# Block-sparse linear and top-2 LoRA linear layers, each with residual layernorm

A Trainium2 kernel in raw Bass for eight cores, and a series of changes to it. Each change is traced through the code, then its result is given.

Each of eight cores holds 2048 tokens as four column blocks `tc` of a bf16 buffer `X`, and walks 256 `UNITS`, each of which is one 128-feature output tile for one block. For a unit the tensor engine accumulates 32 matmuls (plus a LoRA matmul in the second layer) into one of four `pm` banks, the vector engine adds bias and residual and keeps the sums `S1` and `S2`, and the scalar engine squares the result and, except in the last 64 units, spills it to DRAM. Layer 1 results are reloaded over `X` by `sync` and normalised in place; the first half of layer 2 is spilled to `udr` and reloaded into `stg`, the second half stays in `X`, and `final` writes the normalised output. `gpsimd` streams masks, weights and tokens with casting DMAs. Every cross-engine order, and most orders within the vector engine, are explicit semaphore counts such as `s_unit`, `s_evict`, `s_xres` and `s_fin`.

## The reference

~~~python
import numpy as np
import jax
import jax.numpy as jnp
def _softmax(x, axis=-1):
    return jax.nn.softmax(x, axis=axis)
def _gelu(x):
    return jax.nn.gelu(x, approximate=True)
def _silu(x):
    return jax.nn.silu(x)
def _sigmoid(x):
    return jax.nn.sigmoid(x)
def _layernorm(x, axis=-1, eps=1e-5):
    m = jnp.mean(x, axis=axis, keepdims=True)
    v = jnp.var(x, axis=axis, keepdims=True)
    return (x - m) / jnp.sqrt(v + eps)
def _scatter_add(tgt, idx, src, axis=0):
    return tgt.at[idx].add(src)
def _segment_sum(src, seg, n):
    return jax.ops.segment_sum(src, seg, n)
kernel_name = 'mk_seq_postln_d1_jaxref_4096_a33fb0'
def setup_inputs(seed: int = 0):
    np.random.seed(seed)
    _w = jnp.asarray
    def _L0_attn_setup():
        import jax, jax.numpy as jnp
        import numpy as np
        BH = 32
        BW = 32
        key = jax.random.key(seed)
        k1, k2, k3, k4 = jax.random.split(key, 4)
        B, S, K, N = (2, 2048, 4096, 4096)
        data = jax.random.normal(k1, (B, S, K), dtype=jnp.float32)
        weight = jax.random.normal(k2, (N, K), dtype=jnp.float32) * 0.02
        bias = jax.random.normal(k3, (N,), dtype=jnp.float32) * 0.02
        Nb, Kb = (N // BH, K // BW)
        block_on = jax.random.uniform(k4, (Nb, Kb)) < 0.3
        mask = jnp.repeat(jnp.repeat(block_on, BH, axis=0), BW, axis=1).astype(jnp.int32)
        return {'data': data, 'mask': mask, 'weight': weight, 'bias': bias}
    _L0_attn_in = _L0_attn_setup()
    def _L0_ffn_setup():
        import jax, jax.numpy as jnp
        import numpy as np
        E = 8
        R = 16
        TOP_K = 2
        SCALING = 32.0 / 16.0
        D_IN = 4096
        D_OUT = 4096
        key = jax.random.key(seed)
        ks = jax.random.split(key, 6)
        x = jax.random.normal(ks[0], (4, 2048, D_IN), jnp.float32)
        Wb = jax.random.normal(ks[1], (D_OUT, D_IN), jnp.float32) * 0.02
        bias = jax.random.normal(ks[2], (D_OUT,), jnp.float32) * 0.02
        Wr = jax.random.normal(ks[3], (E, D_IN), jnp.float32) * 0.01
        A = jax.random.normal(ks[4], (E, R, D_IN), jnp.float32) * (1.0 / np.sqrt(D_IN))
        Bm = jax.random.normal(ks[5], (E, D_OUT, R), jnp.float32) * 0.01
        return {'x': x, 'Wb': Wb, 'bias': bias, 'Wr': Wr, 'A': A, 'Bm': Bm}
    _L0_ffn_in = _L0_ffn_setup()
    _d = {
        "L0_attn_data": _L0_attn_in["data"],
        "L0_attn_mask": _L0_attn_in["mask"],
        "L0_attn_weight": _L0_attn_in["weight"],
        "L0_attn_bias": _L0_attn_in["bias"],
        "L0_ffn_Wb": _L0_ffn_in["Wb"],
        "L0_ffn_bias": _L0_ffn_in["bias"],
        "L0_ffn_Wr": _L0_ffn_in["Wr"],
        "L0_ffn_A": _L0_ffn_in["A"],
        "L0_ffn_Bm": _L0_ffn_in["Bm"],
    }
    _x0 = _d["L0_attn_data"]
    _d["L0_attn_data"] = jax.random.normal(jax.random.fold_in(jax.random.key(seed), 1), (4, 4096, 4096), dtype=_x0.dtype)
    del _x0
    return _d
def reference(L0_attn_data, L0_attn_mask, L0_attn_weight, L0_attn_bias, L0_ffn_Wb, L0_ffn_bias, L0_ffn_Wr, L0_ffn_A, L0_ffn_Bm):
    def _L0_attn_ref(data, mask, weight, bias):
        import jax, jax.numpy as jnp
        import numpy as np
        BH = 32
        BW = 32
        N, K = weight.shape
        Nb, Kb = (N // BH, K // BW)
        bm = mask.reshape(Nb, BH, Kb, BW).sum(axis=(1, 3)) > 0
        wb = weight.reshape(Nb, BH, Kb, BW) * bm[:, None, :, None].astype(weight.dtype)
        w = wb.reshape(N, K)
        out = jnp.einsum('bsk,nk->bsn', data, w) + bias
        return out
    def _L0_ffn_ref(x, Wb, bias, Wr, A, Bm):
        import jax, jax.numpy as jnp
        import numpy as np
        E = 8
        R = 16
        TOP_K = 2
        SCALING = 32.0 / 16.0
        D_IN = 4096
        D_OUT = 4096
        xf = x.reshape(-1, x.shape[-1])
        T = xf.shape[0]
        logits = xf @ Wr.T
        probs = jax.nn.softmax(logits, axis=-1)
        topk_p, topk_i = jax.lax.top_k(probs, TOP_K)
        topk_p = topk_p / jnp.sum(topk_p, axis=-1, keepdims=True)
        w = jnp.zeros((T, E), xf.dtype).at[jnp.arange(T)[:, None], topk_i].add(topk_p)
        h = jnp.einsum('ti,eri->ter', xf, A)
        lora = jnp.einsum('ter,te,eor->to', h, w, Bm) * SCALING
        base = xf @ Wb.T + bias
        out = (base + lora).reshape(*x.shape[:-1], D_OUT)
        return out
    x = L0_attn_data
    x = _layernorm(x + _L0_attn_ref(x, L0_attn_mask, L0_attn_weight, L0_attn_bias), axis=-1)
    x = _layernorm(x + _L0_ffn_ref(x, L0_ffn_Wb, L0_ffn_bias, L0_ffn_Wr, L0_ffn_A, L0_ffn_Bm), axis=-1)
    return x
~~~

## The kernel

This version passes the check below.

~~~python
import contextlib
import numpy as np
import ml_dtypes
import concourse.bass as bass
import concourse.mybir as mybir
from concourse.bass_utils import run_bass_kernel_spmd
F32 = mybir.dt.float32
BF16 = mybir.dt.bfloat16
I32 = mybir.dt.int32
AX = mybir.AxisListType.X
ALU = mybir.AluOpType
AF = mybir.ActivationFunctionType
BF = ml_dtypes.bfloat16
D = 4096
KT = D // 128
T = 2048
TW = 512
NTC = T // TW
E = 8
R = 16
ER = E * R
EPS = 1e-5
NCORES = 8
NW = 4
WT = KT + 1
NB = 4
NST = 4
NXR = 4
NSQ = 2
NO = 4
GRP = 4
def make_units():
    u = [(0, n, tc) for tc in range(4) for n in range(GRP)]
    u += [(0, n, tc) for n in range(GRP, KT - GRP) for tc in range(4)]
    u += [(0, n, tc) for tc in range(4) for n in range(KT - GRP, KT)]
    u += [(1, n, tc) for tc in (0, 1) for n in range(GRP)]
    u += [(1, n, tc) for n in range(GRP, KT) for tc in (0, 1)]
    u += [(2, n, tc) for n in range(KT - GRP) for tc in (2, 3)]
    u += [(2, n, tc) for tc in (2, 3) for n in range(KT - GRP, KT)]
    return u
UNITS = make_units()
NO_OF = {u: i + 1 for i, u in enumerate(UNITS)}
L1_UNITS = 128
L2A_END = 192
NUNITS = len(UNITS)
def tile_no(ph, n):
    return ph * KT + n
LAST_OF_TILE = {}
for _i, (_ph, _n, _tc) in enumerate(UNITS):
    LAST_OF_TILE[tile_no(_ph, _n)] = _i + 1
def build_program():
    nc = bass.Bass("TRN2", target_bir_lowering=False,
                   dynamic_dma_scratch_size=8192)
    def dram_in(name, shape, dt=F32):
        return nc.dram_tensor(name, shape, dt, kind="ExternalInput").ap()
    xk = dram_in("xk", [NTC, 8, 128, 4 * TW])
    xr = dram_in("xr", [KT, NTC, 128, TW])
    mask = dram_in("mask", [KT, 128, 4096], I32)
    w0 = dram_in("w0", [KT, 128, KT * 128])
    wb = dram_in("wb", [KT, 128, WT * 128])
    ba = dram_in("ba", [128, KT])
    bf_ = dram_in("bf", [128, KT])
    wr = dram_in("wr", [128, KT * E])
    am = dram_in("am", [128, KT * ER])
    out = nc.dram_tensor("out", [NTC, KT, 128, TW], F32,
                         kind="ExternalOutput").ap()
    rdr = nc.dram_tensor("rdr", [NTC, KT, 128, TW], BF16, kind="Internal").ap()
    udr = nc.dram_tensor("udr", [2, KT, 128, TW], BF16, kind="Internal").ap()
    identc = nc.inline_tensor(np.eye(128, dtype=BF), name="identc").ap()
    onesc = nc.inline_tensor(np.ones((128, 128), dtype=np.float32),
                             name="onesc").ap()
    selm = np.zeros((128, E), dtype=np.float32)
    for j in range(4):
        selm[32 * j:32 * j + E] = np.eye(E, dtype=np.float32)
    selc = nc.inline_tensor(selm, name="selc").ap()
    with contextlib.ExitStack() as st:
        sem = lambda name: st.enter_context(nc.semaphore(name))
        sbuf = lambda name, shape, dt: st.enter_context(
            nc.sbuf_tensor(name, shape, dt))
        psum = lambda name: st.enter_context(
            nc.psum_tensor(name, [128, 512], F32))
        X = sbuf("X", [128, NTC * KT * TW], BF16)
        wt = [sbuf(f"wt{i}", [128, WT * 128], BF16) for i in range(NW)]
        ovA = sbuf("ovA", [128, 4096], BF16)
        ovB = sbuf("ovB", [128, 4096], BF16)
        mstg = [ovA[:, i * 2048:(i + 1) * 2048] for i in range(2)]
        at = ovA[:, :]
        ostg = [ovA[:, i * 1024:(i + 1) * 1024].bitcast(F32) for i in range(NO)]
        xres = [ovB[:, i * 1024:(i + 1) * 1024].bitcast(F32)
                for i in range(NXR)]
        g_t = ovB[:, 0:2048]
        wx = ovB[:, 2048:2560]
        wnx = ovB[:, 2560:3072]
        stg = [sbuf(f"stg{i}", [128, TW], BF16) for i in range(NST)]
        S1 = sbuf("S1", [128, T], F32)
        S2 = sbuf("S2", [128, T], F32)
        sq = [sbuf(f"sq{i}", [128, TW], F32) for i in range(NSQ)]
        tmp = sbuf("tmp", [128, 2 * TW], F32)
        rstd = sbuf("rstd", [128, TW], F32)
        nmr = sbuf("nmr", [128, TW], F32)
        lgT = sbuf("lgT", [128, TW], F32)
        ident = sbuf("ident", [128, 128], BF16)
        onesf = sbuf("onesf", [128, 128], F32)
        sel = sbuf("sel", [128, E], F32)
        bat = sbuf("bat", [128, KT], F32)
        bft = sbuf("bft", [128, KT], F32)
        wrt = sbuf("wrt", [128, KT * E + 24], BF16)
        bs = sbuf("bs", [128, 4], F32)
        q = sbuf("q", [128, 4], F32)
        m1 = sbuf("m1", [128, 4], F32)
        dlt = sbuf("dlt", [128, 4 * E], F32)
        exr = sbuf("exr", [128, 4 * E], F32)
        lm = sbuf("lm", [128, 4 * E], F32)
        m2 = sbuf("m2", [128, 4], F32)
        msk = sbuf("msk", [128, 4 * E], F32)
        wv = sbuf("wv", [128, 4 * E], F32)
        smr = sbuf("smr", [128, 4], F32)
        rsr = sbuf("rsr", [128, 4], F32)
        wn = sbuf("wn", [128, 4 * E], BF16)
        pm = [psum(f"pm{i}") for i in range(NB)]
        ph_ = psum("ph")
        plog = psum("plog")
        pstA = psum("pstA")
        pstB = psum("pstB")
        def xt(tc, kt):
            o = (tc * KT + kt) * TW
            return X[:, o:o + TW]
        def xpiece(tc, p):
            o = (tc * KT + 4 * p) * TW
            return X[:, o:o + 4 * TW]
        s_x = [[sem(f"s_x{tc}_{p}") for p in range(8)] for tc in range(NTC)]
        s_r = [[sem(f"s_r{tc}_{p}") for p in range(8)] for tc in range(NTC)]
        s_w = [sem(f"s_w{i}") for i in range(NW)]
        s_mask = [sem(f"s_mask{i}") for i in range(2)]
        s_xres = [sem(f"s_xres{i}") for i in range(NXR)]
        s_spill = [sem(f"s_spill{i}") for i in range(NST)]
        s_urel = [sem(f"s_urel{i}") for i in range(NST)]
        s_out = [sem(f"s_out{i}") for i in range(NO)]
        s_at = sem("s_at")
        s_wr = sem("s_wr")
        s_const = [sem(f"s_const{i}") for i in range(5)]
        s_zero = sem("s_zero")
        s_mred = sem("s_mred")
        s_wm = sem("s_wm")
        s_unit = sem("s_unit")
        s_evict = sem("s_evict")
        s_s1 = sem("s_s1")
        s_sq = sem("s_sq")
        s_s2 = sem("s_s2")
        s_st = sem("s_st")
        s_var = sem("s_var")
        s_ln = sem("s_ln")
        s_rstd = sem("s_rstd")
        s_x1 = sem("s_x1")
        s_h = sem("s_h")
        s_lg = sem("s_lg")
        s_lgc = sem("s_lgc")
        s_tok = sem("s_tok")
        s_dlt = sem("s_dlt")
        s_exp = sem("s_exp")
        s_wn = sem("s_wn")
        s_wexp = sem("s_wexp")
        s_wx = sem("s_wx")
        s_g = sem("s_g")
        s_fin = sem("s_fin")
        s_v = sem("s_v")
        block = st.enter_context(nc.Block())
        @block.gpsimd
        def _(g):
            def load_mask(n):
                for h in range(2):
                    k = 2 * n + h
                    if k >= 2:
                        g.wait_ge(s_mred, k - 1)
                    g.dma_start(mstg[h], mask[n, :, h * 2048:(h + 1) * 2048]
                                ).then_inc(s_mask[h], 16)
            def load_w(ph, n):
                i = tile_no(ph, n)
                if i >= NW:
                    g.wait_ge(s_unit, LAST_OF_TILE[i - NW])
                if ph == 0:
                    g.dma_start(wt[i % NW][:, 0:KT * 128], w0[n, :, :]
                                ).then_inc(s_w[i % NW], 16)
                else:
                    g.dma_start(wt[i % NW][:, :], wb[n, :, :]
                                ).then_inc(s_w[i % NW], 16)
            def load_x(tc, p):
                g.dma_start(xpiece(tc, p), xk[tc, p, :, :]
                            ).then_inc(s_x[tc][p], 16)
            load_mask(0)
            load_w(0, 0)
            for p in range(8):
                load_x(0, p)
            load_mask(1)
            load_w(0, 1)
            for p in range(4):
                load_x(1, p)
            load_mask(2)
            load_w(0, 2)
            for p in range(4, 8):
                load_x(1, p)
            load_mask(3)
            load_w(0, 3)
            for tc in (2, 3):
                for p in range(8):
                    load_x(tc, p)
            for n in range(GRP, KT):
                load_mask(n)
                load_w(0, n)
            g.wait_ge(s_mred, 2 * KT)
            g.dma_start(at, am).then_inc(s_at, 16)
            g.wait_ge(s_zero, 1)
            g.dma_start(wrt[:, 0:KT * E], wr).then_inc(s_wr, 16)
            for ph in (1, 2):
                for n in range(KT):
                    load_w(ph, n)
        @block.sync
        def _(sy):
            sy.dma_start(bat[:, :], ba).then_inc(s_const[0], 16)
            sy.dma_start(bft[:, :], bf_).then_inc(s_const[1], 16)
            sy.dma_start(ident[:, :], identc).then_inc(s_const[2], 16)
            sy.dma_start(onesf[:, :], onesc).then_inc(s_const[3], 16)
            sy.dma_start(sel[:, :], selc).then_inc(s_const[4], 16)
            def reload(tc):
                sy.wait_ge(s_unit, NO_OF[(0, KT - 1, tc)])
                for p in range(8):
                    for kt in range(4 * p, 4 * p + 4):
                        i = NO_OF[(0, kt, tc)] - 1
                        sy.wait_ge(s_spill[i % NST], 16 * (i // NST + 1))
                    sy.dma_start(
                        xpiece(tc, p).rearrange("p (k t) -> p k t", t=TW),
                        rdr[tc, 4 * p:4 * p + 4, :, :].transpose([1, 0, 2])
                    ).then_inc(s_r[tc][p], 16)
            for i in range(L1_UNITS):
                _ph, n, tc = UNITS[i]
                if i >= NXR:
                    sy.wait_ge(s_evict, i - NXR + 1)
                sy.dma_start(xres[i % NXR], xr[n, tc, :, :]
                             ).then_inc(s_xres[i % NXR], 16)
                for c in range(3):
                    if i + 1 - NXR == NO_OF[(0, KT - 1, c)]:
                        reload(c)
            reload(3)
            for k in range(64 + 64):
                if k < 64:
                    i = NO_OF[(1, k % KT, k // KT)] - 1
                    sy.wait_ge(s_spill[i % NST], 16 * (i // NST + 1))
                    if k >= NST:
                        sy.wait_ge(s_fin, k - NST + 1)
                    else:
                        sy.wait_ge(s_spill[k % NST], 16 * (L2A_END // NST))
                        sy.wait_ge(s_s1, L2A_END)
                        sy.wait_ge(s_sq, L2A_END)
                    sy.dma_start(stg[k % NST][:, :], udr[k // KT, k % KT, :, :]
                                 ).then_inc(s_urel[k % NST], 16)
                if k >= NST:
                    j = k - NST
                    sy.wait_ge(s_fin, j + 1)
                    sy.dma_start(out[j // KT, j % KT, :, :], ostg[j % NO]
                                 ).then_inc(s_out[j % NO], 16)
            for j in range(124, 128):
                sy.wait_ge(s_fin, j + 1)
                sy.dma_start(out[j // KT, j % KT, :, :], ostg[j % NO]
                             ).then_inc(s_out[j % NO], 16)
            for s in s_out:
                sy.wait_ge(s, 16 * 128 // NO)
        @block.tensor
        def _(t):
            def stats(k, tc):
                t.wait_ge(s_s1, NO_OF[(0, KT - 1, tc)] if k < 4 else
                          NO_OF[(1 if tc < 2 else 2, KT - 1, tc)])
                t.wait_ge(s_s2, NO_OF[(0, KT - 1, tc)] if k < 4 else
                          NO_OF[(1 if tc < 2 else 2, KT - 1, tc)])
                if k == 0:
                    t.wait_ge(s_const[3], 16)
                else:
                    t.wait_ge(s_var, k)
                t.matmul(pstA[:, :], onesf[:, :], S1[:, tc * TW:(tc + 1) * TW],
                         start=True, stop=True)
                t.matmul(pstB[:, :], onesf[:, :], S2[:, tc * TW:(tc + 1) * TW],
                         start=True, stop=True).then_inc(s_st, 1)
            def low_rank(tc):
                if tc == 0:
                    t.wait_ge(s_at, 16)
                    t.wait_ge(s_wr, 16)
                else:
                    t.wait_ge(s_g, tc)
                for kt in range(KT):
                    if kt % 2 == 0:
                        t.wait_ge(s_x1, tc * 16 + kt // 2 + 1)
                    mm = t.matmul(ph_[:, :], at[:, kt * ER:(kt + 1) * ER],
                                  xt(tc, kt), start=(kt == 0),
                                  stop=(kt == KT - 1))
                mm.then_inc(s_h, 1)
                for kt in range(KT):
                    j = kt % 4
                    mm = t.matmul(plog[32 * j:32 * j + 32, :],
                                  wrt[:, kt * E:kt * E + 32], xt(tc, kt),
                                  start=(kt < 4), stop=(kt >= KT - 4))
                mm.then_inc(s_lg, 1)
            def by_token(tc):
                if tc == 0:
                    t.wait_ge(s_const[4], 16)
                t.wait_ge(s_lgc, tc + 1)
                for b in range(4):
                    mm = t.matmul(pstA[:, b * E:(b + 1) * E],
                                  lgT[:, b * 128:(b + 1) * 128], sel[:, :],
                                  start=True, stop=True)
                mm.then_inc(s_tok, 1)
            def expand(tc):
                if tc == 0:
                    t.wait_ge(s_const[2], 16)
                t.wait_ge(s_wn, tc + 1)
                for b in range(4):
                    mm = t.matmul(plog[:, b * 128:(b + 1) * 128],
                                  wnx[:, b * ER:(b + 1) * ER], ident[:, :],
                                  start=True, stop=True)
                mm.then_inc(s_wexp, 1)
            for i, (ph, n, tc) in enumerate(UNITS):
                slot = tile_no(ph, n) % NW
                w = wt[slot]
                first = ph > 0 and n == 0
                if ph == 1 and n == 0:
                    low_rank(tc)
                if (ph, n, tc) == (2, 0, 2):
                    low_rank(2)
                    t.wait_ge(s_lgc, 3)
                if (ph, n, tc) == (2, 0, 3):
                    low_rank(3)
                if ph == 0:
                    t.wait_ge(s_wm, n + 1)
                else:
                    t.wait_ge(s_w[slot], 16 * (tile_no(ph, n) // NW + 1))
                if i >= NB:
                    t.wait_ge(s_evict, i - NB + 1)
                bank = pm[i % NB]
                for kt in range(KT):
                    if ph == 0 and n == 0 and kt % 4 == 0:
                        t.wait_ge(s_x[tc][kt // 4], 16)
                    mm = t.matmul(bank[:, :], w[:, kt * 128:(kt + 1) * 128],
                                  xt(tc, kt), start=(kt == 0),
                                  stop=(ph == 0 and kt == KT - 1))
                    if first and kt == 5:
                        by_token(tc)
                    if first and kt == 28:
                        expand(tc)
                if ph > 0:
                    if first:
                        t.wait_ge(s_g, tc + 1)
                    mm = t.matmul(bank[:, :], w[:, KT * 128:(KT + 1) * 128],
                                  g_t[:, tc * TW:(tc + 1) * TW],
                                  start=False, stop=True)
                mm.then_inc(s_unit, 1)
                no = i + 1
                if no == 117:
                    stats(0, 0)
                if no == 122:
                    stats(1, 1)
                if no == 135:
                    stats(2, 2)
                if no == 144:
                    stats(3, 3)
                if no == 195:
                    stats(4, 0)
                if no == 212:
                    stats(5, 1)
                if no == 253:
                    stats(6, 2)
            stats(7, 3)
        @block.vector
        def _(v):
            vn = [0]
            def step(inst):
                inst.then_inc(s_v, 1)
                vn[0] += 1
                v.wait_ge(s_v, vn[0])
            def mask_tile(n):
                for h in range(2):
                    v.wait_ge(s_mask[h], 16 * (n + 1))
                    v.tensor_reduce(
                        bs[:, 2 * h:2 * h + 2].unsqueeze(2),
                        mstg[h].rearrange("p (b e) -> p b e", e=1024),
                        AX, ALU.add).then_inc(s_mred, 1)
                v.wait_ge(s_mred, 2 * n + 2)
                step(v.tensor_scalar(q[:, :], bs[:, :], 0.0, None, ALU.is_gt))
                slot = n % NW
                v.wait_ge(s_w[slot], 16 * (n // NW + 1))
                w = wt[slot][:, 0:KT * 128].rearrange("p (k m) -> p k m", m=128)
                for b in range(4):
                    wsl = w[:, :, b * 32:(b + 1) * 32]
                    mm = v.tensor_scalar(wsl, wsl, q[:, b:b + 1], None, ALU.mult)
                    if b < 3:
                        mm.then_inc(s_v, 1)
                        vn[0] += 1
                    else:
                        v.wait_ge(s_v, vn[0])
                        mm.then_inc(s_wm, 1)
            def evict(i):
                ph, n, tc = UNITS[i]
                bank = pm[i % NB]
                v.wait_ge(s_unit, i + 1)
                if ph == 2:
                    dst = xt(tc - 2, n)
                else:
                    dst = stg[i % NST][:, :]
                    if i >= NST:
                        v.wait_ge(s_s1, i - NST + 1)
                        v.wait_ge(s_sq, i - NST + 1)
                        v.wait_ge(s_spill[i % NST], 16 * (i // NST))
                if ph == 0:
                    v.wait_ge(s_xres[i % NXR], 16 * (i // NXR + 1))
                    v.scalar_tensor_tensor(
                        dst, bank[:, :], bat[:, n:n + 1], xres[i % NXR],
                        ALU.add, ALU.add).then_inc(s_evict, 1)
                else:
                    v.scalar_tensor_tensor(
                        dst, bank[:, :], bft[:, n:n + 1], xt(tc, n),
                        ALU.add, ALU.add).then_inc(s_evict, 1)
                sl = slice(tc * TW, (tc + 1) * TW)
                v.wait_ge(s_evict, i + 1)
                v.wait_ge(s_s1, i)
                if n == 0:
                    v.tensor_copy(S1[:, sl], dst).then_inc(s_s1, 1)
                else:
                    v.tensor_tensor(S1[:, sl], S1[:, sl], dst,
                                    ALU.add).then_inc(s_s1, 1)
                v.wait_ge(s_sq, i + 1)
                v.wait_ge(s_s2, i)
                if n == 0:
                    v.tensor_copy(S2[:, sl], sq[i % NSQ][:, :]
                                  ).then_inc(s_s2, 1)
                else:
                    v.tensor_tensor(S2[:, sl], S2[:, sl], sq[i % NSQ][:, :],
                                    ALU.add).then_inc(s_s2, 1)
            def moments(k):
                v.wait_ge(s_st, k + 1)
                if k > 4:
                    v.wait_ge(s_fin, (k - 4) * KT)
                step(v.tensor_scalar(nmr[:, :], pstA[:, :], 1.0 / D, None,
                                     ALU.mult))
                step(v.tensor_tensor(tmp[:, 0:TW], nmr[:, :], nmr[:, :],
                                     ALU.mult))
                step(v.scalar_tensor_tensor(rstd[:, :], pstB[:, :], 1.0 / D,
                                            tmp[:, 0:TW], ALU.mult,
                                            ALU.subtract))
                v.tensor_scalar(rstd[:, :], rstd[:, :], 0.0, EPS,
                                ALU.max, ALU.add).then_inc(s_var, 1)
                v.wait_ge(s_rstd, k + 1)
                step(v.tensor_tensor(nmr[:, :], nmr[:, :], rstd[:, :],
                                     ALU.mult))
            def normalise(tc, p):
                if p % 2 == 0:
                    v.wait_ge(s_r[tc][p // 2], 16)
                o = (tc * KT + 2 * p) * TW
                xs = X[:, o:o + 2 * TW].rearrange("p (k t) -> p k t", t=TW)
                ts = tmp[:, :].rearrange("p (k t) -> p k t", t=TW)
                step(v.tensor_tensor(
                    ts, xs,
                    rstd[:, :].unsqueeze(1).broadcast_to([128, 2, TW]),
                    ALU.mult))
                v.tensor_tensor(
                    xs, ts, nmr[:, :].unsqueeze(1).broadcast_to([128, 2, TW]),
                    ALU.subtract).then_inc(s_x1, 1)
                v.wait_ge(s_x1, tc * 16 + p + 1)
            def copy_logits(tc):
                v.wait_ge(s_lg, tc + 1)
                if tc:
                    v.wait_ge(s_tok, tc)
                v.tensor_copy(lgT[:, :], plog[:, :]).then_inc(s_lgc, 1)
            def route(tc):
                v.wait_ge(s_tok, tc + 1)
                lg = pstA[:, 0:4 * E].rearrange("p (b e) -> p b e", e=E)
                d3 = dlt[:, :].rearrange("p (b e) -> p b e", e=E)
                lm3 = lm[:, :].rearrange("p (b e) -> p b e", e=E)
                wv3 = wv[:, :].rearrange("p (b e) -> p b e", e=E)
                wide = lambda a: a[:, :].unsqueeze(2).broadcast_to([128, 4, E])
                step(v.reduce_max(m1[:, :].unsqueeze(2), lg, axis=AX))
                v.tensor_tensor(d3, lg, wide(m1), ALU.subtract
                                ).then_inc(s_dlt, 1)
                v.wait_ge(s_dlt, tc + 1)
                step(v.tensor_scalar(lm[:, :], dlt[:, :], 0.0, -1e30,
                                     ALU.is_ge, ALU.mult))
                step(v.tensor_tensor(lm[:, :], lm[:, :], dlt[:, :], ALU.add))
                step(v.reduce_max(m2[:, :].unsqueeze(2), lm3, axis=AX))
                step(v.tensor_tensor(
                    msk[:, :].rearrange("p (b e) -> p b e", e=E), d3, wide(m2),
                    ALU.is_ge))
                v.wait_ge(s_exp, tc + 1)
                step(v.tensor_tensor(wv[:, :], exr[:, :], msk[:, :], ALU.mult))
                step(v.reduce_sum(smr[:, :].unsqueeze(2), wv3, axis=AX))
                step(v.reciprocal(rsr[:, :], smr[:, :]))
                step(v.scalar_tensor_tensor(
                    wn[:, :].rearrange("p (b e) -> p b e", e=E), wv3, 2.0,
                    wide(rsr), ALU.mult, ALU.mult))
                if tc:
                    v.wait_ge(s_wexp, tc)
                v.tensor_copy(
                    wnx.rearrange("p (c r) -> p c r", r=R),
                    wn[:, :].unsqueeze(2).broadcast_to([128, 4 * E, R])
                ).then_inc(s_wn, 1)
            def weigh(tc):
                v.wait_ge(s_wx, tc + 1)
                v.wait_ge(s_h, tc + 1)
                v.tensor_tensor(g_t[:, tc * TW:(tc + 1) * TW], ph_[:, :], wx,
                                ALU.mult).then_inc(s_g, 1)
            def final(j):
                tc, n = j // KT, j % KT
                if tc < 2:
                    v.wait_ge(s_urel[j % NST], 16 * (j // NST + 1))
                    src = stg[j % NST][:, :]
                else:
                    src = xt(tc - 2, n)
                if j == 0:
                    v.wait_ge(s_h, 4)
                if j >= NO:
                    v.wait_ge(s_out[j % NO], 16 * (j // NO))
                step(v.tensor_tensor(ostg[j % NO], src, rstd[:, :], ALU.mult))
                v.tensor_tensor(ostg[j % NO], ostg[j % NO], nmr[:, :],
                                ALU.subtract).then_inc(s_fin, 1)
            v.memset(wrt[:, KT * E:KT * E + 24], 0.0).then_inc(s_zero, 1)
            v.wait_ge(s_const[0], 16)
            v.wait_ge(s_const[1], 16)
            fin = 0
            for i, (ph, n, tc) in enumerate(UNITS):
                no = i + 1
                if ph == 0 and tc == 0 and n < GRP:
                    mask_tile(n)
                if ph > 0 and n == 0:
                    if ph == 1 and tc == 0:
                        normalise(1, 14)
                        normalise(1, 15)
                    copy_logits(tc)
                    route(tc)
                    weigh(tc)
                evict(i)
                if no <= 4 * (KT - GRP) - 2 and no >= 14 and (no + 2) % 4 == 0 \
                        and (no + 2) // 4 < KT - GRP:
                    mask_tile((no + 2) // 4)
                if no in (108, 110, 112, 114):
                    mask_tile(KT - GRP + (no - 108) // 2)
                if no == 117:
                    moments(0)
                if 118 <= no <= 123:
                    for p in range(3 * (no - 118), min(16, 3 * (no - 117))):
                        normalise(0, p)
                if no == 123:
                    moments(1)
                if 124 <= no <= 128:
                    for p in range(3 * (no - 124), min(14, 3 * (no - 123))):
                        normalise(1, p)
                if no == 135:
                    moments(2)
                if 136 <= no <= 143:
                    normalise(2, 2 * (no - 136))
                    normalise(2, 2 * (no - 136) + 1)
                if no == 144:
                    moments(3)
                if 145 <= no <= 152:
                    normalise(3, 2 * (no - 145))
                    normalise(3, 2 * (no - 145) + 1)
                if no == 195:
                    moments(4)
                if no == 212:
                    moments(5)
                if 196 <= no <= 211 or 213 <= no <= 228:
                    final(fin)
                    final(fin + 1)
                    fin += 2
                if no == 253:
                    moments(6)
                if 254 <= no <= 255:
                    for _ in range(4):
                        final(fin)
                        fin += 1
            while fin < 96:
                final(fin)
                fin += 1
            moments(7)
            while fin < 128:
                final(fin)
                fin += 1
        @block.scalar
        def _(sc):
            from concourse.hw_specs import get_activation_tables
            for idx, (nm, funcs) in enumerate(
                    get_activation_tables(nc.m.arch).items()):
                if nm == "natural_log_exp_and_others":
                    sc.add_instruction(mybir.InstLoadActFuncSet(
                        name=nc.get_next_instruction_name(),
                        act_func_set_id=idx, ins=[], outs=[]))
                    break
            def deviation(k):
                sc.wait_ge(s_var, k + 1)
                sc.activation(rstd[:, :], rstd[:, :], AF.Ln).then_inc(s_ln, 1)
                sc.wait_ge(s_ln, k + 1)
                sc.activation(rstd[:, :], rstd[:, :], AF.Exp, scale=-0.5
                              ).then_inc(s_rstd, 1)
            def exponentials(tc):
                sc.wait_ge(s_dlt, tc + 1)
                sc.activation(exr[:, :], dlt[:, :], AF.Exp).then_inc(s_exp, 1)
                sc.wait_ge(s_wexp, tc + 1)
                if tc:
                    sc.wait_ge(s_g, tc)
                sc.activation(wx, plog[:, :], AF.Copy).then_inc(s_wx, 1)
            for i, (ph, n, tc) in enumerate(UNITS):
                no = i + 1
                if ph > 0 and n == 0:
                    exponentials(tc)
                src = xt(tc - 2, n) if ph == 2 else stg[i % NST][:, :]
                sc.wait_ge(s_evict, no)
                if i >= NSQ:
                    sc.wait_ge(s_s2, i - NSQ + 1)
                sc.activation(sq[i % NSQ][:, :], src, AF.Square
                              ).then_inc(s_sq, 1)
                if ph == 0:
                    sc.dma_start(rdr[tc, n, :, :], src
                                 ).then_inc(s_spill[i % NST], 16)
                if ph == 1:
                    sc.dma_start(udr[tc, n, :, :], src
                                 ).then_inc(s_spill[i % NST], 16)
                if no in (117, 123, 135, 144, 195, 212, 253):
                    deviation((117, 123, 135, 144, 195, 212, 253).index(no))
            deviation(7)
    return nc
def kernel(L0_attn_data, L0_attn_mask, L0_attn_weight, L0_attn_bias,
           L0_ffn_Wb, L0_ffn_bias, L0_ffn_Wr, L0_ffn_A, L0_ffn_Bm):
    f32 = lambda a: np.asarray(a, dtype=np.float32)
    cont = np.ascontiguousarray
    x = f32(L0_attn_data).reshape(NCORES, NTC, TW, D)
    w0 = f32(L0_attn_weight).reshape(KT, 128, 128, 32).transpose(0, 2, 3, 1)
    mask = np.asarray(L0_attn_mask, dtype=np.int32).reshape(
        KT, 4, 32, 128, 32).transpose(0, 3, 1, 2, 4)
    wb = f32(L0_ffn_Wb).reshape(KT, 128, KT, 128).transpose(0, 3, 2, 1)
    bm = f32(L0_ffn_Bm).reshape(E, KT, 128, R).transpose(1, 0, 3, 2)
    wb = np.concatenate([wb, bm.reshape(KT, ER, 1, 128)], axis=2)
    common = {
        "mask": cont(mask.reshape(KT, 128, 4096)),
        "w0": cont(w0.reshape(KT, 128, KT * 128)),
        "wb": cont(wb.reshape(KT, 128, WT * 128)),
        "ba": cont(f32(L0_attn_bias).reshape(KT, 128).T),
        "bf": cont(f32(L0_ffn_bias).reshape(KT, 128).T),
        "wr": cont(f32(L0_ffn_Wr).reshape(E, KT, 128).transpose(2, 1, 0)
                   .reshape(128, KT * E)),
        "am": cont(f32(L0_ffn_A).reshape(ER, KT, 128).transpose(2, 1, 0)
                   .reshape(128, KT * ER)),
    }
    in_maps = []
    for c in range(NCORES):
        m = dict(common)
        xc = x[c]
        m["xk"] = cont(xc.reshape(NTC, TW, 128, 8, 4).transpose(0, 3, 2, 4, 1)
                       .reshape(NTC, 8, 128, 4 * TW))
        m["xr"] = cont(xc.reshape(NTC, TW, KT, 128).transpose(2, 0, 3, 1))
        in_maps.append(m)
    nc = build_program()
    res = run_bass_kernel_spmd(nc, in_maps, core_ids=list(range(NCORES)))
    shards = [np.asarray(r["out"]).transpose(0, 3, 1, 2).reshape(T, D)
              for r in res.results]
    full = np.concatenate(shards, axis=0)
    return full.reshape(L0_attn_data.shape[0], L0_attn_data.shape[1], D)
~~~

## The check

Each version is built for the chip and then run in the instruction-level simulator with its race detector on. The run must end, and the outputs must be finite and agree with the reference within bounds. A version can fail by a data race (a PSUM bank conflict among them), a semaphore race, a deadlock, NaN or inf, wrong values, a read of memory that it has not written, or a refusal by the build. The simulator fills memory that was never written with NaN and refuses most reads of bytes that still belong to an earlier tile.

## Change 1, to the kernel above

~~~diff
--- before.py
+++ after.py
@@ -54,7 +54,6 @@
     def dram_in(name, shape, dt=F32):
         return nc.dram_tensor(name, shape, dt, kind="ExternalInput").ap()
     xk = dram_in("xk", [NTC, 8, 128, 4 * TW])
-    xr = dram_in("xr", [KT, NTC, 128, TW])
     mask = dram_in("mask", [KT, 128, 4096], I32)
     w0 = dram_in("w0", [KT, 128, KT * 128])
     wb = dram_in("wb", [KT, 128, WT * 128])
@@ -86,8 +85,7 @@
         mstg = [ovA[:, i * 2048:(i + 1) * 2048] for i in range(2)]
         at = ovA[:, :]
         ostg = [ovA[:, i * 1024:(i + 1) * 1024].bitcast(F32) for i in range(NO)]
-        xres = [ovB[:, i * 1024:(i + 1) * 1024].bitcast(F32)
-                for i in range(NXR)]
+        xres = [ovB[:, i * TW:(i + 1) * TW] for i in range(NXR)]
         g_t = ovB[:, 0:2048]
         wx = ovB[:, 2048:2560]
         wnx = ovB[:, 2560:3072]
@@ -222,7 +220,7 @@
             sy.dma_start(onesf[:, :], onesc).then_inc(s_const[3], 16)
             sy.dma_start(sel[:, :], selc).then_inc(s_const[4], 16)
             def reload(tc):
-                sy.wait_ge(s_unit, NO_OF[(0, KT - 1, tc)])
+                sy.wait_ge(s_evict, NO_OF[(0, KT - 1, tc)])
                 for p in range(8):
                     for kt in range(4 * p, 4 * p + 4):
                         i = NO_OF[(0, kt, tc)] - 1
@@ -235,8 +233,16 @@
                 _ph, n, tc = UNITS[i]
                 if i >= NXR:
                     sy.wait_ge(s_evict, i - NXR + 1)
-                sy.dma_start(xres[i % NXR], xr[n, tc, :, :]
-                             ).then_inc(s_xres[i % NXR], 16)
+                if i % GRP == 0 and i < NTC * GRP:
+                    for p in range(8):
+                        sy.wait_ge(s_x[tc][p], 16)
+                o = tc * KT * TW
+                for b in range(4):
+                    sy.dma_start(
+                        xres[i % NXR][32 * b:32 * b + 32, :],
+                        X[4 * n + b:4 * n + b + 1, o:o + KT * TW].rearrange(
+                            "p (k t) -> p k t", t=TW)
+                    ).then_inc(s_xres[i % NXR], 16)
                 for c in range(3):
                     if i + 1 - NXR == NO_OF[(0, KT - 1, c)]:
                         reload(c)
@@ -408,7 +414,7 @@
                         v.wait_ge(s_sq, i - NST + 1)
                         v.wait_ge(s_spill[i % NST], 16 * (i // NST))
                 if ph == 0:
-                    v.wait_ge(s_xres[i % NXR], 16 * (i // NXR + 1))
+                    v.wait_ge(s_xres[i % NXR], 64 * (i // NXR + 1))
                     v.scalar_tensor_tensor(
                         dst, bank[:, :], bat[:, n:n + 1], xres[i % NXR],
                         ALU.add, ALU.add).then_inc(s_evict, 1)
@@ -650,7 +656,6 @@
         xc = x[c]
         m["xk"] = cont(xc.reshape(NTC, TW, 128, 8, 4).transpose(0, 3, 2, 4, 1)
                        .reshape(NTC, 8, 128, 4 * TW))
-        m["xr"] = cont(xc.reshape(NTC, TW, KT, 128).transpose(2, 0, 3, 1))
         in_maps.append(m)
     nc = build_program()
     res = run_bass_kernel_spmd(nc, in_maps, core_ids=list(range(NCORES)))
~~~

The residual operand is now copied from the bf16 `X` into a bf16 `xres` by four on-chip DMAs per unit, replacing the `xr` input, and `reload` waits on `s_evict`. Two things are to be checked: whether row `4 * n + b` of `X` holds the features of partitions `32 * b` onward in tile `n`, and whether `X` stays loaded and unoverwritten for every such read.

`xk` comes from `xc.reshape(NTC, TW, 128, 8, 4).transpose(0, 3, 2, 4, 1)`, so partition p of `X` at index kt holds feature 32p + kt. Partition q of tile `n` needs feature 128n + q. With q = 32b + k this is 32(4n + b) + k, which is row `4 * n + b` at index k. The source is 32 runs of 512 bf16 inside that one partition, and the target is 32 partitions of 512 bf16, so each run meets its partition without a cast.

At i = 0, 4, 8 and 12, the first units of tc 0 to 3, `sync` waits for all eight `s_x[tc][p]`. The loads of tc 2 and 3 need `s_mred` at 6, which `mask_tile(2)` reaches during tc 0. Four copies add 64 per unit, `evict` waits for the whole 64, and unit i's copies wait for `s_evict` at i - 3, the eviction of unit i - 4 from the same slot, so a slot never mixes two units.

`X` is first overwritten by `reload(tc)`, behind `s_evict` at 116, 120, 124 or 128. Every eviction counted there waited for its copies and for `s_unit`. Evictions up to 128 and the `normalise` calls between them use copies and reloads issued before `reload(3)`, so that wait ends.

Verdict: it passes the check.

Result: the version passed the check.

## Change 2, to the kernel above

~~~diff
--- before.py
+++ after.py
@@ -222,7 +222,7 @@
             sy.dma_start(onesf[:, :], onesc).then_inc(s_const[3], 16)
             sy.dma_start(sel[:, :], selc).then_inc(s_const[4], 16)
             def reload(tc):
-                sy.wait_ge(s_unit, NO_OF[(0, KT - 1, tc)])
+                sy.wait_ge(s_evict, NO_OF[(0, KT - 1, tc)])
                 for p in range(8):
                     for kt in range(4 * p, 4 * p + 4):
                         i = NO_OF[(0, kt, tc)] - 1
~~~

In `reload`, the opening wait moves from `s_unit` to `s_evict` with the same count. Two things are to be checked: whether `s_evict` at that count implies that every matmul reading the original `X` of `tc` has finished, and whether the vector engine can reach that count without anything that `sync` issues only after the wait.

`NO_OF[(0, KT - 1, tc)]` is 116, 120, 124 and 128 for the four blocks, the last unit of each block in layer 1. `evict(i)` runs `v.wait_ge(s_unit, i + 1)` before the instruction that increments `s_evict`, and matmuls complete in program order. In this phase only matmuls read the original `X`; the residual comes from `xr` and the scalar engine reads `stg`. The new count therefore implies that all reads of the original block are over.

For c = 0 to 2, `reload(c)` is called at i = 119, 123 and 127, after the loop's own `s_evict` wait for `i - NXR + 1`, which is the same number, so nothing new blocks.

`reload(3)` needs 128 where the loop has seen 124. Evictions 125 to 128 use residuals issued at i = 124 to 127, matmuls that wait for `s_evict` up to 124, and spills by the scalar engine. The calls `normalise(1, 0)` to `normalise(1, 11)` before the last of them need `reload(1)`, issued at i = 123. `normalise(2, ...)` starts only after unit 136, so the vector engine reaches 128 and the wait ends.

Verdict: it passes the check.

Result: the version passed the check.

## Change 3, on top of change 1

~~~diff
--- before.py
+++ after.py
@@ -220,7 +220,7 @@
             sy.dma_start(onesf[:, :], onesc).then_inc(s_const[3], 16)
             sy.dma_start(sel[:, :], selc).then_inc(s_const[4], 16)
             def reload(tc):
-                sy.wait_ge(s_evict, NO_OF[(0, KT - 1, tc)])
+                sy.wait_ge(s_unit, NO_OF[(0, KT - 1, tc)])
                 for p in range(8):
                     for kt in range(4 * p, 4 * p + 4):
                         i = NO_OF[(0, kt, tc)] - 1
~~~

The opening wait of `reload` goes from `s_evict` back to `s_unit`, while `xres` is still filled by DMAs that read `X`. Two things are to be checked: whether for `reload(0)` to `reload(2)` the loop's own `s_evict` wait covers every `xres` read of that `tc`, and whether before `reload(3)` writes `X` the `xres` copies of the last units have finished reading it.

Inside the loop `reload(c)` is called at i = 119, 123 and 127, after the loop's wait for `s_evict` at 116, 120 and 124. Those are the numbers of the last layer 1 units of tc 0, 1 and 2. Each eviction first waited for `64 * (i // NXR + 1)` on its slot, so all copies out of those blocks have landed. The first three reloads are covered.

`reload(3)` follows the loop, whose last `s_evict` wait was for 124. The copies issued at i = 124 to 127 read rows 112 to 127 of `X` over all of block 3, and before its first write into that block `sync` waits for none of them. `s_unit` at 128 counts matmuls, and their highest `s_evict` wait is 124. For p = 0 the `s_spill` waits concern units 12 to 15. `sync` then writes `xpiece(3, 0)` on all 128 partitions, row 112 included, while unit 124's first copy into `xres[0]` may still be reading that row.

Both DMAs are on the `sync` queue, but the Trainium skill's DMA page says that nothing orders DMAs across the 16 engines, over which the copy splits its 32 runs and the reload its 128 partitions. The write of `X` races with the read.

Verdict: it fails with a data race.

Result: the version failed with a data race.

~~~text
RaceCondition: Single-core race (core 0)
WRITE(X) without proper synchronization with prior op READ(X) that updates s_xres0 to 2000, but this WRITE only waited on s_xres0 >= 1984. Both are SDMA packets (numbered per (queue, engine) ring, over the whole run, in the order their producers registered them): prior is packets on HWDGE queue of SP (qSPDynamicHW) engines 0,1,2,3,4,5,6,7,8,9,10,11,12,13,14,15 (#517 on engine 0); current is packets on HWDGE queue of SP (qSPDynamicHW) engines 0,1,2,3,4,5,6,7,8,9,10,11,12,13,14,15 (#541 on engine 0): the two DMAs spray these bytes over their engines differently (or the simulator does not know wh [cut]
[cut]
~~~

## Change 4, to the kernel above

~~~diff
--- before.py
+++ after.py
@@ -434,8 +434,6 @@
                                     ALU.add).then_inc(s_s2, 1)
             def moments(k):
                 v.wait_ge(s_st, k + 1)
-                if k > 4:
-                    v.wait_ge(s_fin, (k - 4) * KT)
                 step(v.tensor_scalar(nmr[:, :], pstA[:, :], 1.0 / D, None,
                                      ALU.mult))
                 step(v.tensor_tensor(tmp[:, 0:TW], nmr[:, :], nmr[:, :],
~~~

The wait on `s_fin` that `moments(k)` made for `k > 4` is removed. Two things are to be checked: whether the last `final` read of `nmr` is ordered before the first write of `nmr` in `moments(k)`, `moments(7)` included, and whether all `(k - 4) * KT` calls of `final` precede `moments(k)` in the vector engine's program.

The last read of `nmr` in `final` is its second `v.tensor_tensor`, which increments `s_fin` and is followed by no wait. The first instruction of `moments(k)` writes `nmr`. For k = 5, `evict(211)` stands between `final(31)` and the write, and its `v.wait_ge(s_evict, i + 1)` waits on an instruction queued behind the read on a FIFO engine. For k = 6, evictions after `final(63)` do the same.

For k = 7, `final(95)` is directly followed by `moments(7)`. The `step` in `final(95)` waits only for its first `tensor_tensor`. The remaining wait, `s_st` at 8, comes from `stats(7, 3)`, which depends on `s_s1` and `s_s2` at 256 and `s_var` at 7, all produced before `final(72)`. Nothing that the vector engine waits for before the write covers the subtract that reads `nmr`. The Trainium skill's VectorE page says, of a read after a write, that the drain between ops is not a data-visibility fence; adjacency likely gives this write after a read no order either.

The calls are in place: 32 precede `moments(5)`, 64 precede `moments(6)` and 96 precede `moments(7)`. The missing order is completion: block 3's mean is written into `nmr` against block 2's last read.

Verdict: it fails with a data race.

Result: the version failed with a data race.

~~~text
RaceCondition: Single-core race (core 0)
WRITE(nmr) without proper synchronization with prior op READ(nmr) which is DVE instruction #1400, but this WRITE is only synchronized with DVE instructions through #1399.
Prior Instruction I-14641 : DVE TensorTensor out=[dt.float32@ovA_set+1536:[[2048, 128], [1, 512]]] in=[dt.float32@ovA_set+1536:[[2048, 128], [1, 512]], dt.float32@nmr_set:[[512, 128], [1, 512]]] op=AluOpType.subtract  update:S[s_fin]++1
Current Instruction I-14643 : DVE TensorScalarPtr out=[dt.float32@nmr_set:[[512, 128], [1, 512]]] in=[dt.float32@pstA_set:[[512, 128], [1, 512]], 0.000244140625] op0=AluOpType.mult reverse0=False op1=AluOpType.bypass reverse1=False apply_transpose=False is_tensor_scalar_addr=False is_scalar_tensor_tensor=False is_tensor_tensor_scan=False negate_second_output=False  update:S[s_v]++1
~~~

## Change 5, on top of change 1

~~~diff
--- before.py
+++ after.py
@@ -85,7 +85,8 @@
         mstg = [ovA[:, i * 2048:(i + 1) * 2048] for i in range(2)]
         at = ovA[:, :]
         ostg = [ovA[:, i * 1024:(i + 1) * 1024].bitcast(F32) for i in range(NO)]
-        xres = [ovB[:, i * TW:(i + 1) * TW] for i in range(NXR)]
+        xres = [ovB[:, i * 1024:(i + 1) * 1024].bitcast(F32)
+                for i in range(NXR)]
         g_t = ovB[:, 0:2048]
         wx = ovB[:, 2048:2560]
         wnx = ovB[:, 2560:3072]
~~~

The `xres` slots return to fp32 views of 1024 bf16 columns of `ovB` each, while the DMAs that fill them still read `X`. Two things are to be checked: whether the source and destination dtypes of those DMAs are a pair that the `sync` queue can carry, and whether the wider slots share no bytes of `ovB` with `g_t`, `wx` or `wnx` while either is live.

`X` is declared `BF16`, and the source of each copy is a slice of `X` rearranged to 32 runs of 512 bf16 elements. The target is `xres[i % NXR][32 * b:32 * b + 32, :]`, and `xres` is now 1024 bf16 columns of `ovB` seen through `.bitcast(F32)`, which is 512 fp32 columns. The element counts agree, 32 × 512 on both sides, but the dtypes do not, so the DMA has to convert bf16 to fp32.

These copies are `sy.dma_start` calls. The Trainium skill's DMA page ties a cast during a DMA to the software path issued from GpSimd and says that this is enforced at build time. The very first copy, at i = 0 and b = 0, is already such a cast on `sync`, so `build_program()` stops there.

The four wider slots cover columns 0 to 4095 of `ovB` and so overlap `g_t`, `wx` and `wnx`. Those are first written during the routing of unit 129, after `evict(127)` has read its residual and waited for `s_evict` at 128. The shared bytes are never live together, and the dtype pair alone decides.

Verdict: the build refuses it.

Result: the version was refused by the build.

~~~text
ValueError: only gpsimd can initiate dmas that cast (dtypes that differ, or float32r to float32r), but attempted to cast in_=AP(tensor=SBTensorHandle(name='X', shape=VecI64([128, 65536]), dtype=dt.bfloat16, base_partition=0, manual_sbuf_range=None, manual_base_name=None, donated_from=None), offset=0, ap=[[65536, 1], [512, 32], [1, 512]], const_val=None, runtime_checks=(), dep_tracking_offset=None) to out=AP(tensor=SBTensorHandle(name='ovB', shape=VecI64([128, 2048]), dtype=dt.float32, base_partition=0, manual_sbuf_range=None, manual_base_name=None, donated_from=None), offset=0, ap=[[2048, 32], [1, 512]], const_val=None, runtime_checks=(), dep_tracking_offset=None)
  line 661, in kernel: nc = build_program()
  line 216, in build_program: @block.sync
  line 242, in _: sy.dma_start(
~~~
